# A change to a kernel

A Trainium2 kernel in raw Bass. Each change is traced through the code before it is run; then its result is given, and at the end why.

## The inputs

From the reference program:

~~~python
kernel_name = 'mk_flamingo_gated_d4_seqx_r8_8ae23c'
~~~

The reference program's inputs, by name, type and shape:

~~~text
x: float32 [128, 64, 128]
ctx_1024: float32 [128, 64, 128]
mask_BxS_ik0: int32 [128, 64]
mask_Bx1xSxS2_ik1: int32 [128, 1, 64, 64]
mask_BxS2_ik1: int32 [128, 64]
g_xattn: float32 [4]
g_ffn: float32 [4]
L0_xattn_igate_w: float32 [8, 384]
L0_xattn_igate_b: float32 [8]
L0_xattn_fgate_w: float32 [8, 384]
L0_xattn_fgate_b: float32 [8]
L0_xattn_norm_w: float32 [128]
L0_ffn_w1_w: float32 [512, 128]
L0_ffn_w1_s: float32 [512]
L0_ffn_w2_w: float32 [512, 128]
L0_ffn_w2_s: float32 [512]
L0_ffn_h1_w: float32 [512, 512]
L0_ffn_h1_s: float32 [512]
L0_ffn_h2_w: float32 [512, 512]
L0_ffn_h2_s: float32 [512]
L0_ffn_w3_w: float32 [128, 512]
L0_ffn_w3_s: float32 [128]
L1_xattn_wq: float32 [128, 128]
L1_xattn_bq: float32 [128]
L1_xattn_wk: float32 [128, 128]
L1_xattn_bk: float32 [128]
L1_xattn_wv: float32 [128, 128]
L1_xattn_bv: float32 [128]
L1_xattn_wo: float32 [128, 128]
L1_xattn_bo: float32 [128]
L1_ffn_w_gate: float32 [384, 128]
L1_ffn_w_up: float32 [384, 128]
L1_ffn_w_down: float32 [128, 384]
L2_xattn_W_out: float32 [128, 128]
L2_xattn_b_out: float32 [128]
L2_ffn_Wg: float32 [8, 128, 128]
L2_ffn_Wu: float32 [8, 128, 128]
L2_ffn_Wd: float32 [8, 128, 128]
L2_ffn_Wr: float32 [128, 8]
L2_ffn_temperature: float32 [1]
L3_xattn_Wq_w: float32 [128, 128]
L3_xattn_Wq_b: float32 [128]
L3_xattn_Wk_w: float32 [128, 128]
L3_xattn_Wk_b: float32 [128]
L3_ffn_wqkv: float32 [2, 128, 1536]
L3_ffn_q_scale: float32 [2, 64]
L3_ffn_k_scale: float32 [2, 64]
L3_ffn_wo: float32 [2, 512, 128]
L3_ffn_ln_g: float32 [2, 128]
L3_ffn_ln_b: float32 [2, 128]
L3_ffn_w1: float32 [2, 128, 682]
L3_ffn_b1: float32 [2, 682]
L3_ffn_w2: float32 [2, 341, 128]
L3_ffn_b2: float32 [2, 128]
~~~

## The kernel

This version passes the check below. Parts that the changes do not touch are left out, as marked.

~~~python
from contextlib import ExitStack
import numpy as np
import concourse.bass as bass
from concourse import mybir
F32 = mybir.dt.float32
BF16 = mybir.dt.bfloat16
I32 = mybir.dt.int32
I16 = mybir.dt.int16
ALU = mybir.AluOpType
ACT = mybir.ActivationFunctionType
AX = mybir.AxisListType.X
P = 128
S = 64
NB = 128
NT = NB * S // P
PAIRS = NT // 2
CH = 512
NCH = NB * S // CH
CHUNK_PAIRS = NCH // 2
TPC = CH // P
# ... lines 21 to 24 left out
class Stage:
# ... lines 26 to 34 left out
    def sb(self, name, shape, dt=F32):
        return self.stack.enter_context(self.nc.sbuf_tensor(f"{self.name}_{name}", list(shape), dt))
# ... lines 37 to 47 left out
def at(it, j, lag, work, pairs=PAIRS):
# ... lines 49 to 52 left out
    for it in (-1, 0):
# ... lines 54 to 58 left out
    for it in (pairs - 1, pairs):
# ... lines 60 to 63 left out
def done(it, j, back=0):
    return it * 4 + j + 1 + BEFORE - back
def ahead(it, j, more):
    later = done(it, j, -more)
    return min(later, NT + BEFORE) if isinstance(it, int) else later
def at4(it, j, lag, work, quads=QUADS):
    quad, j = it + (j + lag) // 4, (j + lag) % 4
    if not isinstance(quad, int) or 0 <= quad < quads:
        work(quad, j)
def steps4(eng, step, quads=QUADS):
    for it in (-1, 0):
# ... lines 75 to 79 left out
    for it in (quads - 1, quads):
# ... lines 81 to 150 left out
def gated_memory(nc, m, d):
    H, W = 8, 16
    KW = H * S
    with Stage(nc, "gates") as st:
# ... lines 155 to 160 left out
        bank = [m.A[j][:, 0:CH].rearrange("p (t k) -> p t k", t=TPC) for j in range(2)]
# ... lines 162 to 248 left out
    with Stage(nc, "memory") as st:
# ... lines 250 to 256 left out
        names = ("ctx_in ctx2_in normed_x turned copied keys_apart a_apart values_apart scored z_done max_done"
                 " shifted exped weighted c_turned c_copied mixed floor_in floored den_abs den_max den_eps den_inv"
# ... lines 259 to 262 left out
        with nc.Block() as block:
# ... lines 264 to 297 left out
            def _(dve):
# ... lines 299 to 301 left out
                def shift(it, j):
# ... lines 303 to 308 left out
                    dve.tensor_tensor(dmat[j][:], z, spread_heads(top[j][:], S), ALU.subtract)\
                       .then_inc(e["shifted"][j], 1)
                    dve.tensor_tensor(low[j][:], top[j][:], m.fsum[:, it * 2 + j, :], ALU.add)\
                       .then_inc(e["floor_in"][j], 1)
                def weigh(it, j):
                    dve.wait_ge(e["exped"][j], past(it + 1))
                    dve.wait_ge(e["scored"][j], past(it + 1))
                    dve.tensor_tensor(dmat[j][:], per_head(m.A[j][:, CH:CH + KW], H, S), dmat[j][:], ALU.mult)\
                       .then_inc(e["weighted"][j], 1)
                def outputs(it, j):
# ... lines 319 to 332 left out
                def step(it, j):
                    at(it, j, -1, weigh)
                    at(it, j, 2, norm_x)
                    at(it, j, -2, outputs)
# ... lines 337 to 339 left out
            def _(act):
                def copy_x(it, j):
                    act.wait_ge(turned[j], past(it + 1))
                    act.wait_ge(e["scored"][j], past(it))
                    act.activation(qT[j][:], m.A[j][:, CH:CH + P], ACT.Copy, scale=float(W) ** -0.5).then_inc(copied[j], 1)
                def exps(it, j):
                    act.wait_ge(e["shifted"][j], past(it + 1))
# ... lines 347 to 349 left out
                def copy_c(it, j):
                    act.wait_ge(e["c_turned"][j], past(it + 1))
                    act.wait_ge(e["mixed"][j], past(it))
                    act.copy(cT[j][:], m.B[j][:, CH:CH + KW].rearrange("p (g q) -> p g q", q=P))\
                       .then_inc(e["c_copied"][j], 1)
                def step(it, j):
                    at(it, j, -1, copy_c)
                    at(it, j, 1, copy_x)
                    at(it, j, 0, exps)
                steps(act, step)
            @block.tensor
            def _(pe):
                def turn_x(it, j):
                    pe.wait_ge(normed_x[j], past(it + 1))
                    pe.wait_ge(e["weighted"][j], past(it))
                    pe.transpose(m.A[j][:, CH:CH + P], xn[j][:], m.ident[:]).then_inc(turned[j], 1)
                def decays(it, j):
                    pe.wait_ge(e["a_apart"][j], past(it + 1))
                    pe.wait_ge(e["shifted"][j], past(it))
# ... lines 369 to 371 left out
                def scores(it, j):
                    pe.wait_ge(copied[j], past(it + 1))
                    pe.wait_ge(e["keys_apart"][j], past(it + 1))
                    for n in range(0, H, 2):
                        for b in range(2):
                            last = pe.matmul(m.A[j][b * S:b * S + S, CH + n * S:CH + (n + 2) * S],
                                             qT[j][:, b * S:b * S + S], kx[j][:, b, n:n + 2], start=True, stop=True)
                    last.then_inc(e["scored"][j], 1)
                def turn_c(it, j):
# ... lines 381 to 383 left out
                    for g in range(H // 2):
                        last = pe.transpose(m.B[j][:, CH + g * P:CH + g * P + P], c[:, g * P:g * P + P], m.ident[:])
                    last.then_inc(e["c_turned"][j], 1)
                def mix(it, j):
# ... lines 388 to 397 left out
                def step(it, j):
# ... lines 399 to 402 left out
                    at(it, j, -1, mix)
                steps(pe, step)
    with Stage(nc, "headnorm") as st:
# ... lines 406 to 409 left out
        names = "sums averaged centered squared summed spread root inverted normed_h weighted added"
        n = {name: st.sem2(name) for name in names.split()}
        with nc.Block() as block:
# ... lines 413 to 420 left out
            def _(dve):
# ... lines 422 to 429 left out
                def variance(it, j):
                    dve.wait_ge(n["squared"][j], past(it + 1))
                    dve.wait_ge(n["root"][j], past(it))
# ... lines 433 to 435 left out
                def invert(it, j):
                    dve.wait_ge(n["root"][j], past(it + 1))
                    dve.reciprocal(mean[j][:], mean[j][:]).then_inc(n["inverted"][j], 1)
                def update(it, j):
                    xs = m.X[:, bass.ds(it * 8 + 4 * j, TPC), :]
                    dve.wait_ge(n["weighted"][j], past(it + 1))
                    dve.tensor_tensor(xs, xs, out[j][:], ALU.add).then_inc(n["added"][j], 1)
                    dve.wait_ge(n["added"][j], past(it + 1))
# ... lines 444 to 454 left out
            def _(act):
# ... lines 456 to 459 left out
                def root(it, j):
                    act.wait_ge(n["spread"][j], past(it + 1))
                    act.activation(mean[j][:], var[j][:], ACT.Sqrt).then_inc(n["root"][j], 1)
                def step(it, j):
                    at(it, j, 0, root, CHUNK_PAIRS)
# ... lines 465 to 467 left out
            def _(pool):
                pool.wait_ge(scaled, 1)
                with pool.Fori(0, CHUNK_PAIRS) as it:
                    for j in range(2):
                        pool.wait_ge(n["inverted"][j], past(it + 1))
                        pool.wait_ge(n["added"][j], past(it))
# ... lines 474 to 482 left out
def feature_major(nc, m, name, dst, router=None, prefetch=()):
    with Stage(nc, name) as st:
# ... lines 485 to 488 left out
        bank = [m.A[j][:, 0:CH].rearrange("p (t k) -> p t k", t=TPC) for j in range(2)]
# ... lines 490 to 550 left out
def add_tiles(dve, m, added, count, it, first, y):
    xs = m.X[:, bass.ds(first, TPC), :]
    dve.tensor_tensor(xs, xs, y, ALU.add).then_inc(added, 1)
    dve.wait_ge(added, past(count))
# ... lines 555 to 557 left out
def l0_ffn(nc, m, d, own):
# ... lines 559 to 568 left out
    with Stage(nc, "l0f") as st:
        gate, hid, mid, y = (st.two(n, [P, F, CH]) for n in ("gate", "hid", "mid", "y"))
# ... lines 571 to 573 left out
        down, scaled_y, added = st.sem2("down"), st.sem2("scaled_y"), st.sem2("added")
        banks = [m.A[0][:, 0:CH], m.A[0][:, CH:2 * CH], m.B[0][:, 0:CH], m.B[0][:, CH:2 * CH]], \
                [m.A[1][:, 0:CH], m.A[1][:, CH:2 * CH], m.B[1][:, 0:CH], m.B[1][:, CH:2 * CH]]
        with nc.Block() as block:
# ... lines 578 to 621 left out
            def _(dve):
                dve.tensor_scalar(s3[:], s3[:], m.tanh_g[:, 4:5], None, ALU.mult).then_inc(scaled, 1)
                dve.wait_ge(scaled, 1)
                with dve.Fori(0, NCH // 2) as it:
# ... lines 626 to 630 left out
                    for j in range(2):
# ... lines 632 to 636 left out
                        add_tiles(dve, m, added[j], it + 1, it, it * 8 + 4 * j, z)
def l2_ffn(nc, m, d, own):
    E = 8
# ... lines 640 to 642 left out
    mix = own.enter_context(nc.sbuf_tensor("l2f_mix", [P, NT, E], F32))
# ... lines 644 to 654 left out
    feature_major(nc, m, "l2f_turn", xnT, router=(wr, mix),
                  prefetch=[(wg[:], d["l2f_wg"]), (wu[:], d["l2f_wu"]), (wd[:], d["l2f_wd"])])
    with Stage(nc, "route") as st:
# ... lines 658 to 662 left out
        with nc.Block() as block:
            @block.vector
            def _(dve):
# ... lines 666 to 671 left out
                then(dve.tensor_scalar(flat(mix), flat(mix), temp[:], None, ALU.mult))
# ... lines 673 to 703 left out
                dve.tensor_tensor(mix[:], w[:], spread_heads(total[:], E), ALU.mult)
            @block.scalar
            def _(act):
                act.wait_ge(step, 2)
                act.activation(inh[:], mix[:], ACT.Exp, scale=-1.0).then_inc(exped, 1)
# ... lines 709 to 711 left out
    with Stage(nc, "l2f") as st:
        gate, hid = st.two("gate", [P, 2, CH]), st.two("hid", [P, 2, CH])
        up, silued, hidden, down = (st.sem2(n) for n in ("up", "silued", "hidden", "down"))
        added = [st.counter(f"added{j}", TPC + 1) for j in range(2)]
        def used(experts):
            return (experts + 1) * TPC + 1
        bank = lambda j, e, n: (m.A, m.B)[e % 2][j][:, n * CH:n * CH + CH]
        with nc.Block() as block:
# ... lines 720 to 731 left out
            def _(pe):
                def expand(it, e, j):
                    x = xnT[:, bass.ds(it * 8 + 4 * j, TPC), :]
                    pe.wait_ge(added[j], used(it * E + e - 1))
# ... lines 736 to 761 left out
            def _(dve):
# ... lines 763 to 766 left out
                def add(it, e, j):
                    dve.wait_ge(down[j], past(it * E + e + 1))
                    dve.wait_ge(added[j], used(it * E + e))
                    for t in range(TPC):
                        tile = it * 8 + 4 * j + t
                        dve.scalar_tensor_tensor(m.X[:, tile, :], bank(j, e, 0)[:, t * P:t * P + P],
                                                 mix[:, tile, e:e + 1], m.X[:, tile, :],
                                                 ALU.mult, ALU.add).then_inc(added[j], 1)
                def measure(it, j):
                    dve.wait_ge(added[j], used(it * E + E))
# ... lines 777 to 792 left out
def attention16(nc, m, d, name, projected, gate_at):
    H, W = 16, 8
    E, R = 4, 4
    G = H // 2
    NW = 2 * (W + 1)
    with Stage(nc, name) as st:
# ... lines 799 to 801 left out
        if projected:
# ... lines 803 to 822 left out
        (normed_x, moved, turned, v_made, copied, q_made, k_set, q_set, spread, values, scored, max_done, shifted, exped, p_turned,
         p_copied, mixed, inverted, o_done, o_turned, o_copied, out_done, updated, added) = (
            st.counter(n, BEFORE) for n in (
                "normed_x", "moved", "turned", "v_made", "copied", "q_made", "k_set", "q_set", "spread", "values", "scored", "max_done",
                "shifted", "exped", "p_turned", "p_copied", "mixed", "inverted", "o_done", "o_turned", "o_copied",
                "out_done", "updated", "added"))
# ... lines 829 to 831 left out
        turned_p, mixes, inputs = m.B[0], m.B[1][:, 0:CH], m.B[1][:, CH:2 * CH]
        out = mixes[:, 0:G * NW].rearrange("p (h w) -> p h w", h=H)
        if projected:
            turned_o, y_out = mixes[:, G * NW:G * NW + P], inputs[:, P:2 * P]
        else:
            turned_o, y_out = inputs[:, P:2 * P], inputs[:, 2 * P:3 * P]
        x_in, k_out, v_out = inputs[:, 0:P], inputs[:, P:2 * P], inputs[:, 2 * P:3 * P]
        n_masked = 2 + 7 * projected
        with nc.Block() as block:
            @block.sync
            def _(sp):
                for tile, src in loads:
                    sp.dma_start(tile, src).then_inc(loaded, 16)
                def load_ctx(it, j):
                    t = it * 4 + j
                    sp.wait_ge(v_made if projected else spread, done(it, j, 4))
                    sp.dma_start(ctxT[j][:], d["ctxT"][t]).then_inc(ctx_in[j], 16)
                    if not projected:
# ... lines 850 to 857 left out
            def _(pool):
# ... lines 859 to 861 left out
                def spread_k(it, j):
                    if projected:
# ... lines 864 to 867 left out
                    k = (kT[j % 2] if projected else ctxT[j])[:].rearrange("p (b k) -> p b k", b=2)
# ... lines 869 to 885 left out
                def step(it, j):
                    at4(it, j, 1, spread_k)
                    if not projected:
# ... lines 889 to 892 left out
            def _(dve):
# ... lines 894 to 896 left out
                def shift(it, j):
# ... lines 898 to 901 left out
                    dve.tensor_tensor(prob[j % 2][:].rearrange("p (r e) k -> p r e k", r=R), s_heads,
                                      top[j % 2][:, :, :, None].broadcast_to([P, R, E, S]), ALU.subtract)\
                       .then_inc(shifted, 1)
                def outputs(it, j):
# ... lines 906 to 911 left out
                def update(it, j):
                    t = it * 4 + j
                    dve.wait_ge(out_done, done(it, j))
                    dve.wait_ge(moved, done(it, j))
                    if projected:
                        dve.wait_ge(q_set, ahead(it, j, 5))
                    dve.scalar_tensor_tensor(m.X[:, t, :], y_out, m.tanh_g[:, gate_at:gate_at + 1], m.X[:, t, :],
                                             ALU.mult, ALU.add).then_inc(added, 1)
                def measure(it, j):
                    t = it * 4 + j
                    dve.wait_ge(added, done(it, j))
                    dve.bn_stats(m.S6[:, t, :], m.X[:, t, :])
                if projected:
# ... lines 925 to 927 left out
                if projected:
# ... lines 929 to 931 left out
                if projected:
# ... lines 933 to 939 left out
                def step(it, j):
                    if projected:
                        at4(it, j, -4, update)
                    at4(it, j, 0, shift)
                    if not projected:
                        at4(it, j, -3, update)
                    at4(it, j, -2, outputs)
                    at4(it, j, -4 if projected else -3, measure)
# ... lines 948 to 950 left out
            def _(act):
                def copy_o(it, j):
                    act.wait_ge(o_turned, done(it, j))
                    if not projected:
                        act.wait_ge(turned, ahead(it, j, 5))
                    act.wait_ge(out_done, done(it, j, 2))
                    act.copy(oT[j % 2][:], turned_o).then_inc(o_copied, 1)
                def copy_p(it, j):
                    act.wait_ge(p_turned, done(it, j))
                    act.wait_ge(mixed, done(it, j, 2))
                    act.copy(pT[j % 2][:].rearrange("p g q -> p (g q)"), turned_p[:]).then_inc(p_copied, 1)
# ... lines 962 to 975 left out
                def exps(it, j):
                    by = scale[:, bass.ds(it * 4 + j, 1)] if projected else float(P) ** -0.5
                    act.wait_ge(shifted, done(it, j))
                    act.activation(prob[j % 2][:], prob[j % 2][:], ACT.Exp, scale=by).then_inc(exped, 1)
                def set_q(it, j):
                    act.wait_ge(q_made if projected else turned, done(it, j))
                    act.wait_ge(scored, done(it, j, 2))
                    if projected:
                        act.wait_ge(out_done, done(it, j, 5) if not isinstance(it, int) else max(done(it, j, 5), BEFORE))
# ... lines 985 to 990 left out
                def step(it, j):
                    at4(it, j, -3, copy_o)
                    if not projected:
                        at4(it, j, 2, set_q)
                    at4(it, j, -1, copy_p)
                    if projected:
# ... lines 997 to 999 left out
                    at4(it, j, 0, exps)
                    if projected:
# ... lines 1002 to 1004 left out
            def _(pe):
                def scores(it, j):
                    pe.wait_ge(shifted, done(it, j, 1))
                    if not projected:
# ... lines 1009 to 1013 left out
                    for r in range(R):
                        for b in range(2):
                            rows_of, c = slice(r * 32, r * 32 + 32), slice(b * S, b * S + S)
                            last = pe.matmul(s[c, r], qT[j % 2][rows_of, c], kx[j % 2][rows_of, b],
                                             start=projected, stop=True)
                    last.then_inc(scored, 1)
                def turn_o(it, j):
                    pe.wait_ge(o_done, done(it, j))
                    if not projected:
                        pe.wait_ge(added, done(it, j, 1))
                        pe.wait_ge(q_set, ahead(it, j, 4))
                    pe.transpose(turned_o, o[j % 2][:], m.ident[:]).then_inc(o_turned, 1)
                def turn_p(it, j):
                    pe.wait_ge(exped, done(it, j))
                    pe.wait_ge(p_copied, done(it, j, 1))
# ... lines 1029 to 1032 left out
                def turn_x(it, j):
                    pe.wait_ge(normed_x, done(it, j))
                    pe.wait_ge(q_set, done(it, j, 1))
                    pe.wait_ge(added, done(it, j, 6) if not isinstance(it, int) else max(done(it, j, 6), BEFORE))
# ... lines 1037 to 1050 left out
                def mix(it, j):
                    pe.wait_ge(values, done(it, j))
                    pe.wait_ge(o_copied if projected else o_done, done(it, j, 1))
                    pe.wait_ge(p_copied, done(it, j))
# ... lines 1055 to 1060 left out
                def project_o(it, j):
                    pe.wait_ge(o_copied, done(it, j))
                    pe.wait_ge(values if projected else q_set, ahead(it, j, 5))
                    pe.wait_ge(added, done(it, j, 1))
                    pe.matmul(y_out, oT[j % 2][:], wo[:], start=True, stop=True).then_inc(out_done, 1)
                pe.wait_ge(loaded, 16 * len(loads))
                last = pe.matmul(x_in, m.ones_row[:], bo[:], start=True, stop=not projected)
                if projected:
# ... lines 1069 to 1073 left out
                def step(it, j):
                    at4(it, j, 0, scores)
                    at4(it, j, -3, turn_o)
                    if not projected:
                        at4(it, j, 2, turn_x)
                    at4(it, j, -1, turn_p)
                    if projected:
                        at4(it, j, 2, turn_x)
                        at4(it, j, 2, make_kv)
                    at4(it, j, -2, mix)
                    if projected:
# ... lines 1085 to 1091 left out
def l3_xattn(nc, m, d, own):
    with Stage(nc, "l3x") as st:
# ... lines 1094 to 1105 left out
        (ctx_in, normed_x, turned, copied, proj, q_set, scored, times, plus, max_done, exped,
         p_turned, p_copied, mixed, inverted, gated, added) = (
            st.sem2(n) for n in ("ctx_in", "normed_x", "turned", "copied", "proj", "q_set", "scored",
                                 "times", "plus", "max_done", "exped", "p_turned", "p_copied", "mixed",
                                 "inverted", "gated", "added"))
        with nc.Block() as block:
# ... lines 1112 to 1127 left out
            def _(dve):
# ... lines 1129 to 1145 left out
                def update(it, j):
# ... lines 1147 to 1149 left out
                    dve.scalar_tensor_tensor(m.X[:, t, :], m.B[j][:, 2 * P:3 * P], inv[j][:], m.X[:, t, :],
                                             ALU.mult, ALU.add).then_inc(added[j], 1)
                def measure(it, j):
                    dve.wait_ge(added[j], past(it + 1))
# ... lines 1154 to 1168 left out
            def _(act):
# ... lines 1170 to 1178 left out
                def exps(it, j):
# ... lines 1180 to 1187 left out
                def copy_p(it, j):
                    act.wait_ge(p_turned[j], past(it + 1))
                    act.wait_ge(mixed[j], past(it))
                    act.copy(pT[j][:], m.B[j][:, CH:CH + P]).then_inc(p_copied[j], 1)
                act.wait_ge(loaded, 16 * len(loads))
                act.wait_ge(zeroed, 2)
                def step(it, j):
                    at(it, j, 1, set_qk)
                    at(it, j, -1, copy_p)
                    at(it, j, 2, copy_x)
                    at(it, j, 0, exps)
                steps(act, step)
            @block.tensor
            def _(pe):
# ... lines 1202 to 1205 left out
                def project(it, j):
# ... lines 1207 to 1210 left out
                def scores(it, j):
                    pe.wait_ge(q_set[j], past(it + 1))
                    pe.wait_ge(added[j], past(it))
# ... lines 1214 to 1217 left out
                def turn_p(it, j):
                    pe.wait_ge(exped[j], past(it + 1))
                    pe.transpose(m.B[j][:, CH:CH + P], prob[j][:], m.ident[:]).then_inc(p_turned[j], 1)
                def mix(it, j):
                    pe.wait_ge(p_copied[j], past(it + 1))
# ... lines 1223 to 1226 left out
                def step(it, j):
                    at(it, j, 1, project)
                    at(it, j, 0, scores)
                    at(it, j, -1, turn_p)
                    at(it, j, 2, turn_x)
                    at(it, j, -1, mix)
# ... lines 1233 to 1249 left out
def l1_ffn(nc, m, d, own):
# ... lines 1251 to 1262 left out
    banks = [[r[j][:, h * CH:h * CH + CH] for r in (m.A, m.B) for h in range(2)] for j in range(2)]
# ... lines 1264 to 1315 left out
    with Stage(nc, "l1f_x") as st:
# ... lines 1317 to 1319 left out
        bank = [m.A[j][:, 0:CH].rearrange("p (t k) -> p t k", t=TPC) for j in range(2)]
# ... lines 1321 to 1378 left out
    def tokens(t, o, it):
        return t[:, o, bass.ds(it * CH, CH)]
    def done(c, o):
        return c * F + o + 1 + F
# ... lines 1383 to 1398 left out
    with Stage(nc, "l1f_ug") as st:
        ur, gr, sig, h = (st.sb(n, [P, F, CH]) for n in ("ur", "gr", "sig", "h"))
# ... lines 1401 to 1486 left out
    with Stage(nc, "l1f_h") as st:
        sig, h, hr, prod = (st.sb(n, [P, F, CH]) for n in ("sig", "h", "hr", "prod"))
# ... lines 1489 to 1551 left out
    with Stage(nc, "l1f_down") as st:
        prod, oq = st.two("prod", [P, F, CH]), st.two("oq", [P, F, CH])
        multiplied, rounded, quantized, down, added = (
            st.sem2(n) for n in ("multiplied", "rounded", "quantized", "down", "added"))
        with nc.Block() as block:
            @block.vector
            def _(dve):
# ... lines 1559 to 1567 left out
                def update(it, j):
                    xs = m.X[:, bass.ds(it * 8 + 4 * j, TPC), :]
                    dve.wait_ge(down[j], past(it + 1))
                    dve.scalar_tensor_tensor(xs, banks[j][0].rearrange("p (t w) -> p t w", t=TPC), m.tanh_g[:, 5:6], xs,
                                             ALU.mult, ALU.add).then_inc(added[j], 1)
                    dve.wait_ge(added[j], past(it + 1))
                    for t in range(TPC):
                        dve.bn_stats(m.S6[:, it * 8 + 4 * j + t, :], m.X[:, it * 8 + 4 * j + t, :])
                def step(it, j):
                    at(it, j, 1, multiply, CHUNK_PAIRS)
                    at(it, j, 0, quantize, CHUNK_PAIRS)
                    at(it, j, -1, update, CHUNK_PAIRS)
                steps(dve, step, CHUNK_PAIRS)
            @block.scalar
            def _(act):
                def scale_and_round(it, j):
                    act.wait_ge(down[j], past(it))
                    for o in range(F):
                        act.wait_ge(multiplied[j], past(it * F + o + 1))
                        act.activation(oq[j][:, o], prod[j][:, o], ACT.Identity, scale=col(O_F), bias=rnd[:])\
                           .then_inc(rounded[j], 1)
                def step(it, j):
                    at(it, j, 1, scale_and_round, CHUNK_PAIRS)
                steps(act, step, CHUNK_PAIRS)
            @block.tensor
            def _(pe):
                def contract(it, j):
                    pe.wait_ge(quantized[j], past(it + 1))
                    pe.wait_ge(added[j], past(it))
                    for t in range(TPC):
                        for o in range(F):
                            last = pe.matmul(banks[j][0][:, t * P:t * P + P], oq[j][:, o, t * P:t * P + P],
                                             wT[:, 2 * F + o], start=(o == 0), stop=(o == F - 1))
                    last.then_inc(down[j], 1)
                def step(it, j):
                    at(it, j, 0, contract, CHUNK_PAIRS)
                steps(pe, step, CHUNK_PAIRS)
HEADS3, W3 = 8, 64
INNER = HEADS3 * W3
HID3 = int(P * 4 * 2 / 3)
PARTS3 = [(n, min(P, HID3 - n)) for n in range(0, HID3, P)]
def local_attention(nc, m, d, y, layer):
    G = HEADS3 // 2
    with Stage(nc, f"la{layer}") as st:
        wq, wk, wv = (st.sb(n, [P, INNER]) for n in ("wq", "wk", "wv"))
        wo = st.sb("wo", [P, G, P])
        cos, sin = st.sb("cos", [P, 2, W3]), st.sb("sin", [P, 2, W3])
        by, by_swapped = st.sb("by", [P, 2, W3]), st.sb("by_swapped", [P, 2, W3])
        loads = [(wq, d["l3f_wq"][layer]), (wk, d["l3f_wk"][layer]), (wv, d["l3f_wv"][layer]),
                 (wo, d["l3f_wo"][layer]), (cos, d["c_cos"]), (sin, d["c_sin"]), (by, d["l3f_scale"][layer]),
                 (by_swapped, d["l3f_scale_swapped"][layer])]
        hs, hT = ([st.sb(f"{n}{j}", [P, P]) for j in range(4)] for n in ("hs", "hT"))
        sq, scaled, turned, sines = (st.two(n, [P, 2, INNER]) for n in ("sq", "scaled", "turned", "sines"))
        length, rlen = st.two("length", [P, 2 * HEADS3]), st.two("rlen", [P, 2 * HEADS3])
        error = st.two("error", [P, 2 * HEADS3])
        qkT = st.two("qkT", [P, 2, G, P])
        vd = [st.sb(f"vd{j}", [P, 2, G, W3 + 1]) for j in range(4)]
        prob, pT = st.two("prob", [P, G, 2, S]), st.two("pT", [P, G, P])
        top, inv = st.two("top", [P, 2, G]), st.two("inv", [P, 2, G])
        o, oT = st.two("o", [P, INNER]), st.two("oT", [P, G, P])
        loaded, ready, ones_set, tiles_free, lengths_seen = (
            st.sem(n) for n in ("loaded", "ready", "ones_set", "tiles_free", "lengths_seen"))
        h_in = [st.sem(f"h_in{j}") for j in range(4)]
        (h_turned, h_copied, qk_made, squared, summed, floored, logged, rooted, root_squared, unit_made, factor_made,
         refined, scaled_qk, cosed, sined,
         rotated, qk_turned, q_copied, qk_copied, v_made, v_kept, scored, max_done, shifted, exped, p_turned, p_copied, mixed,
         inverted, o_done, o_turned, o_copied, out_done, added) = (
            st.counter(n, BEFORE) for n in (
                "h_turned", "h_copied", "qk_made", "squared", "summed", "floored", "logged", "rooted",
                "root_squared", "unit_made", "factor_made", "refined",
                "scaled_qk", "cosed", "sined", "rotated", "qk_turned", "q_copied", "qk_copied", "v_made", "v_kept", "scored",
                "max_done", "shifted", "exped", "p_turned", "p_copied", "mixed", "inverted", "o_done", "o_turned",
                "o_copied", "out_done", "added"))
        made, keyed, tried, used = m.A[0], m.A[1], m.B[0], m.B[1]
        banks = lambda x: x[:].rearrange("p (u c) -> p u c", u=2)
# ... lines 1643 to 1649 stand in the diff
        lo, hi = slice(0, W3 // 2), slice(W3 // 2, W3)
        along = lambda w: sin[:, :, None, w].broadcast_to([P, 2, HEADS3, W3 // 2])
        with nc.Block() as block:
            @block.sync
            def _(sp):
                for tile, src in loads:
                    sp.dma_start(tile[:], src).then_inc(loaded, 16)
                def shift_in(it, j):
                    t = it * 4 + j
                    sp.wait_ge(h_turned, done(it, j, 4))
                    sp.dma_start(hs[j][:, 0:S], y[:, t, 0:S]).then_inc(h_in[j], 16)
                    for b in range(0, P, S):
                        sp.dma_start(hs[j][b + 1:b + S, S:P], y[b:b + S - 1, t, S:P]).then_inc(h_in[j], 16)
                sp.wait_ge(ones_set, 8)
                def step(it, j):
                    at4(it, j, 4, shift_in)
                steps4(sp, step)
            @block.scalar
            def _(act):
                def copy_qk(it, j):
                    act.wait_ge(qk_turned, done(it, j))
                    act.wait_ge(scored, done(it, j, 2))
                    act.copy(qkT[j % 2][:, 0].rearrange("p g q -> p (g q)"), keyed[:, 0:CH]).then_inc(q_copied, 1)
                    act.copy(qkT[j % 2][:, 1].rearrange("p g q -> p (g q)"), keyed[:, CH:2 * CH])\
                        .then_inc(qk_copied, 1)
                def root(it, j):
                    act.wait_ge(floored, done(it, j))
                    act.wait_ge(scaled_qk, done(it, j, 2))
                    act.activation(rlen[j % 2][:], length[j % 2][:], ACT.Ln, scale=65536.0).then_inc(logged, 1)
                    act.wait_ge(logged, done(it, j))
                    act.activation(rlen[j % 2][:], rlen[j % 2][:], ACT.Exp, scale=-0.5).then_inc(rooted, 1)
                def copy_p(it, j):
                    act.wait_ge(p_turned, done(it, j))
                    act.wait_ge(mixed, done(it, j, 2))
                    act.copy(pT[j % 2][:].rearrange("p (n g) q -> p n (g q)", n=2), turned_p).then_inc(p_copied, 1)
                def copy_o(it, j):
                    act.wait_ge(o_turned, done(it, j))
                    act.wait_ge(out_done, done(it, j, 2))
                    act.copy(oT[j % 2][:].rearrange("p g q -> p (g q)"), turned_o).then_inc(o_copied, 1)
                def exps(it, j):
                    act.wait_ge(shifted, done(it, j))
                    act.activation(prob[j % 2][:], prob[j % 2][:], ACT.Exp, scale=8.0).then_inc(exped, 1)
                def values(it, j):
                    act.wait_ge(v_made, done(it, j))
                    act.wait_ge(mixed, done(it, j, 4))
                    act.copy(vd[j][:, :, :, 0:W3], made_v.rearrange("p (b g w) -> p b g w", b=2, g=G))\
                       .then_inc(v_kept, 1)
                def copy_h(it, j):
                    act.wait_ge(h_turned, done(it, j))
                    act.wait_ge(v_made, done(it, j, 4))
                    act.copy(hT[j][:], turned_h).then_inc(h_copied, 1)
                def squares(it, j):
                    act.wait_ge(qk_made, done(it, j))
                    act.wait_ge(summed, done(it, j, 2))
                    act.activation(sq[j % 2][:].rearrange("p n c -> p (n c)"), made[:], ACT.Square).then_inc(squared, 1)
# ... lines 1705 to 1718 stand in the diff
                def cosines(it, j):
                    dve.wait_ge(squared, done(it, j))
                    dve.wait_ge(scaled_qk, done(it, j, 2))
                    dve.tensor_tensor(heads(turned[j % 2][:]), made_heads,
                                      cos[:, :, None, :].broadcast_to([P, 2, HEADS3, W3]), ALU.mult)\
                       .then_inc(cosed, 1)
                def sine_terms(it, j):
                    z = heads(sines[j % 2][:])
                    dve.wait_ge(rotated, done(it, j, 2))
                    dve.tensor_tensor(z[:, :, :, lo], made_heads[:, :, :, hi], along(lo), ALU.mult)
                    dve.tensor_tensor(z[:, :, :, hi], made_heads[:, :, :, lo], along(hi), ALU.mult).then_inc(sined, 1)
                def lengths(it, j):
                    dve.wait_ge(squared, done(it, j))
                    dve.wait_ge(refined, done(it, j, 2))
                    dve.tensor_reduce(length[j % 2][:], sq[j % 2][:].rearrange("p n (h w) -> p (n h) w", h=HEADS3), AX,
                                      ALU.add).then_inc(summed, 1)
                def shift(it, j):
                    dve.wait_ge(scored, done(it, j))
                    dve.tensor_reduce(top[j % 2][:], sim, AX, ALU.max).then_inc(max_done, 1)
                    dve.wait_ge(max_done, done(it, j))
                    dve.wait_ge(p_turned, done(it, j, 2))
                    dve.tensor_tensor(prob[j % 2][:].rearrange("p g u k -> p u g k"), sim,
                                      top[j % 2][:, :, :, None].broadcast_to([P, 2, G, S]), ALU.subtract)\
                       .then_inc(shifted, 1)
                def add(it, j):
                    t = it * 4 + j
                    dve.wait_ge(out_done, done(it, j))
# ... lines 1746 to 1751 stand in the diff
                    dve.tensor_tensor(o[j % 2][:].rearrange("p (g u w) -> p u g w", g=G, u=2), out[:, :, :, 0:W3],
                                      inv[j % 2][:, :, :, None].broadcast_to([P, 2, G, W3]), ALU.mult)\
                       .then_inc(o_done, 1)
                for j in range(4):
                    dve.memset(hs[j][:], 0.0).then_inc(ones_set, 1)
                    dve.memset(vd[j][:, :, :, W3:W3 + 1], 1.0).then_inc(ones_set, 1)
                dve.wait_ge(loaded, 16 * len(loads))
                dve.scalar_tensor_tensor(cos[:], cos[:], 256.0, by[:], ALU.mult, ALU.mult).then_inc(ready, 1)
                dve.scalar_tensor_tensor(sin[:], sin[:], 256.0, by_swapped[:], ALU.mult, ALU.mult).then_inc(ready, 1)
# ... lines 1761 to 1771 stand in the diff
                def refine(it, j):
                    x, r, e = length[j % 2][:], rlen[j % 2][:], error[j % 2][:]
                    pool.wait_ge(rooted, done(it, j))
                    pool.tensor_tensor(e, r, r, ALU.mult).then_inc(root_squared, 1)
                    pool.wait_ge(root_squared, done(it, j))
                    pool.tensor_tensor(e, e, x, ALU.mult).then_inc(unit_made, 1)
                    pool.wait_ge(unit_made, done(it, j))
                    pool.sem_inc(lengths_seen, 1)
                    pool.tensor_scalar(e, e, -32768.0, 1.5, ALU.mult, ALU.add).then_inc(factor_made, 1)
                    pool.wait_ge(factor_made, done(it, j))
                    pool.tensor_tensor(r, r, e, ALU.mult).then_inc(refined, 1)
                def scale(it, j):
                    by_head = lambda x: x[j % 2][:].rearrange("p n (h w) -> p (n h) w", h=HEADS3)
                    pool.wait_ge(refined, done(it, j))
                    pool.wait_ge(rotated, done(it, j))
                    pool.wait_ge(qk_turned, done(it, j, 2))
                    pool.tensor_tensor(by_head(scaled), by_head(turned), spread_heads(rlen[j % 2][:], W3), ALU.mult)\
                        .then_inc(scaled_qk, 1)
                def rotate(it, j):
                    pool.wait_ge(cosed, done(it, j))
                    pool.wait_ge(sined, done(it, j))
                    pool.tensor_tensor(turned[j % 2][:], turned[j % 2][:], sines[j % 2][:], ALU.add)\
                        .then_inc(rotated, 1)
                def floor(it, j):
                    pool.wait_ge(summed, done(it, j))
                    pool.sem_inc(lengths_seen, 1)
                    pool.tensor_scalar(length[j % 2][:], length[j % 2][:], 3e38, 1e-24, ALU.min, ALU.max)\
                        .then_inc(floored, 1)
                def step(it, j):
                    at4(it, j, 1, refine)
                    at4(it, j, 1, scale)
                    at4(it, j, 2, rotate)
                    at4(it, j, 2, floor)
                steps4(pool, step)
            @block.tensor
            def _(pe):
                def turn_qk(it, j):
                    pe.wait_ge(scaled_qk, done(it, j))
                    pe.wait_ge(v_kept, done(it, j))
                    pe.wait_ge(h_copied, ahead(it, j, 3))
                    for n in range(2):
                        for g in range(G):
                            last = pe.transpose(keyed[:, n * CH + g * P:n * CH + g * P + P],
                                                scaled[j % 2][:, n, g * P:g * P + P], m.ident[:])
# ... lines 1816 to 1821 stand in the diff
                    last.then_inc(p_turned, 1)
                def turn_o(it, j):
                    pe.wait_ge(o_done, done(it, j))
                    for g in range(G):
                        last = pe.transpose(turned_o[:, g * P:g * P + P], o[j % 2][:, g * P:g * P + P], m.ident[:])
                    last.then_inc(o_turned, 1)
                def make_qk(it, j):
                    pe.wait_ge(h_copied, done(it, j))
                    pe.wait_ge(sined, done(it, j, 1))
# ... lines 1831 to 1837 stand in the diff
                    pe.matmul(banks(tried)[:, 1, 0:G * S], m.ident_bf[:], repeat_heads(m.causal_bf[:], G),
                              start=True, stop=False)
                    for g in range(G):
                        for b in range(2):
                            for u in range(2):
                                r, c = slice(u * S, u * S + S), slice(b * S, b * S + S)
                                last = pe.matmul(sim[c, u, g], qkT[j % 2][r, 0, g, c], qkT[j % 2][r, 1, g, c],
                                                 start=False, stop=(g == G - 1))
                    last.then_inc(scored, 1)
                def project(it, j):
                    pe.wait_ge(o_copied, done(it, j))
                    for g in range(G):
                        last = pe.matmul(projected, oT[j % 2][:, g], wo[:, g], start=(g == 0), stop=(g == G - 1))
                    last.then_inc(out_done, 1)
                def turn_h(it, j):
                    pe.wait_ge(h_in[j], it * 48 + 48)
                    pe.wait_ge(qk_copied, done(it, j, 4))
                    pe.wait_ge(h_copied, done(it, j, 1))
                    pe.transpose(turned_h, hs[j][:], m.ident[:]).then_inc(h_turned, 1)
                def make_v(it, j):
                    pe.wait_ge(q_copied, done(it, j, 1))
                    for b in range(2):
                        for u in range(2):
                            last = pe.matmul(made_v[u * S:u * S + S, b * G * W3:(b + 1) * G * W3],
                                             hT[j][:, b * S:b * S + S],
                                             wv[:].rearrange("p (g u w) -> p g u w", g=G, u=2)[:, :, u],
                                             start=True, stop=True)
# ... lines 1865 to 1871 stand in the diff
                        for b in range(2):
                            for u in range(2):
                                r, c = slice(u * S, u * S + S), slice(b * S, b * S + S)
                                last = pe.matmul(out[c, u, g], pT[j % 2][r, g, c], vd[j][r, b, g],
                                                 start=True, stop=True)
                    last.then_inc(mixed, 1)
                pe.wait_ge(loaded, 16 * len(loads))
# ... lines 1879 to 1892 stand in the diff
        F = len(PARTS3)
        w1, w2 = st.sb("w1", [P, 2 * HID3]), st.sb("w2", [P, F, P])
        b1, b2 = st.sb("b1", [P, 2, F]), st.sb("b2", [1, P])
        lg, lb = st.sb("lg", [P, 1]), st.sb("lb", [P, 1])
        loads = [(w1, "l3f_w1"), (w2, "l3f_w2"), (b1, "l3f_b1"), (b2, "l3f_b2"), (lg, "l3f_lg"), (lb, "l3f_lb")]
        half_power = st.sb("half_power", [P, TPC])
        h, hT = st.two("h", [P, TPC, P]), st.two("hT", [P, CH])
        stats = st.two("stats", [P, TPC, 6])
        mean, delta, var, rstd = (st.two(n, [P, TPC]) for n in ("mean", "delta", "var", "rstd"))
        gate, hid = st.two("gate", [P, F, CH]), st.two("hid", [P, F, CH])
        loaded, ready = st.sem("loaded"), st.sem("ready")
        (moved, h_set, stat, parts, terms, aggregated, rooted, normed_h, turned, copied, up, gelued, hidden, down, added) = (
            st.sem2(n) for n in ("moved", "h_set", "stat", "parts", "terms", "aggregated", "rooted", "normed_h", "turned",
                                 "copied", "up", "gelued", "hidden", "down", "added"))
        A0, A1 = [x[:, 0:CH] for x in m.A], [x[:, CH:2 * CH] for x in m.A]
        B0, B1 = [x[:, 0:CH] for x in m.B], [x[:, CH:2 * CH] for x in m.B]
        up_bank = lambda j, o: (A0, A1)[o % 2][j]
        gate_bank = lambda j, o: (B0, B1)[o % 2][j]
        with nc.Block() as block:
            @block.sync
            def _(sp):
                for tile, src in loads:
                    sp.dma_start(tile[:], d[src][layer]).then_inc(loaded, 16)
            @block.vector
            def _(dve):
                def shift_in(it, j):
                    ty = y[:, bass.ds(it * 8 + 4 * j, TPC), :]
                    dve.wait_ge(turned[j], past(it))
                    dve.tensor_copy(h[j][:, :, 0:S], ty[:, :, 0:S])
                    dve.wait_ge(moved[j], past(it + 1))
                    dve.tensor_copy(h[j][:, :, S:P], A0[j][:, 0:TPC * S].rearrange("p (t w) -> p t w", t=TPC))\
                       .then_inc(h_set[j], 1)
                def moments(it, j):
                    dve.wait_ge(h_set[j], past(it + 1))
                    for t in range(TPC):
                        last = dve.bn_stats(stats[j][:, t], h[j][:, t])
                    last.then_inc(stat[j], 1)
                    dve.wait_ge(stat[j], past(it + 1))
                    mean_e, m2_e, mean_o, m2_o = (stats[j][:, :, k] for k in (1, 2, 4, 5))
                    dve.wait_ge(normed_h[j], past(it))
                    dve.tensor_tensor(mean[j][:], mean_e, mean_o, ALU.add)
                    dve.tensor_tensor(delta[j][:], mean_e, mean_o, ALU.subtract)
                    dve.tensor_tensor(var[j][:], m2_e, m2_o, ALU.add).then_inc(parts[j], 1)
                    dve.wait_ge(parts[j], past(it + 1))
                    dve.tensor_scalar(mean[j][:], mean[j][:], 0.5, None, ALU.mult)
                    dve.scalar_tensor_tensor(delta[j][:], delta[j][:], 0.25, delta[j][:], ALU.mult, ALU.mult)
                    dve.tensor_scalar(var[j][:], var[j][:], 1.0 / P, 1e-5, ALU.mult, ALU.add).then_inc(terms[j], 1)
                    dve.wait_ge(terms[j], past(it + 1))
                    dve.tensor_tensor(var[j][:], var[j][:], delta[j][:], ALU.add).then_inc(aggregated[j], 1)
                def normalize(it, j):
                    dve.wait_ge(rooted[j], past(it + 1))
                    for t in range(TPC):
                        last = dve.tensor_scalar(h[j][:, t], h[j][:, t], mean[j][:, t:t + 1], rstd[j][:, t:t + 1],
                                                 ALU.subtract, ALU.mult)
                    last.then_inc(normed_h[j], 1)
                def products(it, j, some):
                    dve.wait_ge(down[j], past(it))
                    for o in some:
                        k = PARTS3[o][1]
                        dve.wait_ge(gelued[j], past(it * F + o + 1))
                        dve.scalar_tensor_tensor(hid[j][0:k, o], up_bank(j, o)[0:k], b1[0:k, 0, o:o + 1],
                                                 gate[j][0:k, o], ALU.add, ALU.mult).then_inc(hidden[j], 1)
                def add(it, j):
                    dve.wait_ge(down[j], past(it + 1))
                    ty = y[:, bass.ds(it * 8 + 4 * j, TPC), :]
                    dve.tensor_tensor(ty, ty, A1[j].rearrange("p (t w) -> p t w", t=TPC), ALU.add)\
                       .then_inc(added[j], 1)
                dve.wait_ge(loaded, 16 * len(loads))
                def step(it, j):
                    at(it, j, -2, add, CHUNK_PAIRS)
                    at(it, j, 1, shift_in, CHUNK_PAIRS)
                    at(it, j, 1, moments, CHUNK_PAIRS)
                    at(it, j, 0, lambda it, j: products(it, j, (0,)), CHUNK_PAIRS)
                    at(it, j, 1, normalize, CHUNK_PAIRS)
                    at(it, j, 0, lambda it, j: products(it, j, range(1, F)), CHUNK_PAIRS)
# ... lines 1968 to 1994 left out
            def _(pe):
# ... lines 1996 to 2004 left out
                def expand(it, j):
                    pe.wait_ge(copied[j], past(it + 1))
                    pe.wait_ge(added[j], past(it))
# ... lines 2008 to 2048 left out
class Memory:
    def __init__(self, nc, ctx):
        def sb(name, shape, dt=F32):
            return ctx.enter_context(nc.sbuf_tensor(name, list(shape), dt))
# ... lines 2053 to 2069 left out
        self.B = [ctx.enter_context(nc.psum_tensor(f"B{j}", [P, 1024], F32)) for j in range(2)]
# ... lines 2071 to 2122 left out
    both = lambda t: np.ascontiguousarray(np.tile(np.stack([t * scale, t / scale], axis=1), (2, 1, 1)).astype(f))
# ... lines 2124 to 2199 left out
~~~

## The check

Each version is built for the chip and then run in the instruction-level simulator with its race detector on. The run must end, and the outputs must be finite and agree with the reference within bounds. A version can fail by a data race, a semaphore race, a deadlock, NaN or inf, wrong values, a read of memory that it has not written, or a refusal by the build. The simulator fills memory that was never written with NaN and refuses most reads of bytes that still belong to an earlier tile. The race detector takes semaphore waits and drains, with what follows from them, as order. Queue order serves between TensorE's matmuls and transposes, except in the row-tile case below; on another engine it does not order a compute instruction's write after an earlier compute instruction's read, whatever the distance. It also counts as data races, when nothing orders them, two engines on one PSUM bank and 32-partition quadrant, reads included; two matmuls from different row tiles of one tiling mode into one bank and quadrant; and two Pool instructions in which different Q7 cores both read or both write the same 16 partitions, the cores being counted from each operand's start partition. A wait on an engine's compute instruction covers its earlier compute instructions. Most reads of SBUF or PSUM bytes last written under another tensor's name are refused, padding included.

## Change 1, to the kernel above

~~~diff
--- before.py
+++ after.py
@@ -1643,7 +1643,7 @@
         sim = banks(tried)[:, :, 0:G * S].rearrange("p u (g k) -> p u g k", g=G)
         turned_p = banks(tried)[:, :, G * S:CH]
         out = banks(used)[:, :, 0:G * (W3 + 1)].rearrange("p u (g w) -> p u g w", g=G)
-        turned_o, projected = used[:, 0:CH], used[:, CH:CH + P]
+        turned_o, projected = used[:, 0:CH], used[:, 2 * CH - P:2 * CH]
         turned_h, made_v = keyed[:, CH:CH + P], keyed[:, 0:CH]
         heads = lambda x: x.rearrange("p n (h w) -> p n h w", h=HEADS3)
         made_heads = made[:].rearrange("p (n h w) -> p n h w", n=2, h=HEADS3)
@@ -1705,14 +1705,14 @@
                 act.preload_act_table_set("natural_log_exp_and_others")
                 act.wait_ge(ones_set, 8)
                 def step(it, j):
+                    at4(it, j, 1, root)
                     at4(it, j, 0, copy_qk)
-                    at4(it, j, -1, copy_p)
-                    at4(it, j, -2, copy_o)
+                    at4(it, j, -2, copy_p)
+                    at4(it, j, -1, exps)
+                    at4(it, j, -3, copy_o)
                     at4(it, j, 4, copy_h)
                     at4(it, j, 1, values)
-                    at4(it, j, 0, exps)
                     at4(it, j, 3, squares)
-                    at4(it, j, 2, root)
                 steps4(act, step)
             @block.vector
             def _(dve):
@@ -1746,6 +1746,7 @@
                     dve.tensor_tensor(y[:, t, :], y[:, t, :], projected, ALU.add).then_inc(added, 1)
                 def outputs(it, j):
                     dve.wait_ge(mixed, done(it, j))
+                    dve.wait_ge(out_done, done(it, j, 1))
                     dve.reciprocal(inv[j % 2][:], out[:, :, :, W3]).then_inc(inverted, 1)
                     dve.wait_ge(inverted, done(it, j))
                     dve.wait_ge(o_turned, done(it, j, 2))
@@ -1761,11 +1762,11 @@
                 dve.wait_ge(ready, 2)
                 def step(it, j):
                     at4(it, j, 2, cosines)
+                    at4(it, j, -3, outputs)
                     at4(it, j, 2, sine_terms)
                     at4(it, j, 0, shift)
-                    at4(it, j, -2, add)
+                    at4(it, j, -4, add)
                     at4(it, j, 2, lengths)
-                    at4(it, j, -1, outputs)
                 steps4(dve, step)
             @block.gpsimd
             def _(pool):
@@ -1816,6 +1817,7 @@
                     last.then_inc(qk_turned, 1)
                 def turn_p(it, j):
                     pe.wait_ge(exped, done(it, j))
+                    pe.wait_ge(shifted, ahead(it, j, 1))
                     for g in range(G):
                         last = pe.transpose(turned_p[:, g // 2, g % 2 * P:g % 2 * P + P],
                                             prob[j % 2][:, g].rearrange("p u k -> p (u k)"), m.ident[:])
@@ -1831,7 +1833,8 @@
                     pe.matmul(made[:, 0:CH], hT[j][:], wq[:], start=True, stop=True)
                     pe.matmul(made[:, CH:2 * CH], hT[j][:], wk[:], start=True, stop=True).then_inc(qk_made, 1)
                 def scores(it, j):
-                    pe.wait_ge(p_copied, done(it, j, 1))
+                    pe.wait_ge(p_copied, done(it, j, 2))
+                    pe.wait_ge(shifted, done(it, j, 1))
                     pe.matmul(banks(tried)[:, 0, 0:G * S], m.ident_bf[:], repeat_heads(m.causal_bf[:], G),
                               start=True, stop=False)
                     pe.wait_ge(qk_copied, done(it, j))
@@ -1865,7 +1868,8 @@
                     last.then_inc(v_made, 1)
                 def mix(it, j):
                     pe.wait_ge(v_kept, done(it, j))
-                    pe.wait_ge(added, done(it, j, 1))
+                    pe.wait_ge(added, done(it, j, 2))
+                    pe.wait_ge(o_copied, done(it, j, 1))
                     pe.wait_ge(p_copied, done(it, j))
                     pe.sem_inc(tiles_free, 1)
                     for g in range(G):
@@ -1879,14 +1883,14 @@
                 pe.wait_ge(ones_set, 8)
                 def step(it, j):
                     at4(it, j, 0, turn_qk)
-                    at4(it, j, -1, turn_p)
-                    at4(it, j, -2, turn_o)
+                    at4(it, j, -2, turn_p)
                     at4(it, j, 1, make_v)
+                    at4(it, j, -3, turn_o)
                     at4(it, j, 4, turn_h)
                     at4(it, j, 0, scores)
-                    at4(it, j, -2, project)
                     at4(it, j, 3, make_qk)
-                    at4(it, j, -1, mix)
+                    at4(it, j, -2, mix)
+                    at4(it, j, -3, project)
                 steps4(pe, step)
 def gated_gelu(nc, m, d, y, layer):
     with Stage(nc, f"gg{layer}") as st:
~~~

### Trace

1. The hunks in order.
 - `projected` moves from `used[:, 512:640]` to `used[:, 896:1024]` (B[1], second bank).
 - ACT step: `root` goes from lag 2 to lag 1 and first, `copy_p` to -2, `exps` to -1, `copy_o` to -3.
 - `outputs` gains a wait on `out_done` of the previous tile.
 - DVE step: `outputs` to -3 and between `cosines` and `sine_terms`, `add` to -4.
 - `turn_p` gains `shifted` one tile ahead.
 - `scores` waits for `p_copied` two back and `shifted` one back, in place of `p_copied` one back.
 - `mix` waits for `added` two back and `o_copied` one back, in place of `added` one back.
 - PE step: `turn_p` and `mix` to -2, `turn_o` and `project` to -3, `project` last.

2. Geometry. G=4, S=64, W3=64. `sim` is columns 0:256 of both banks of `tried`; `turned_p` is 256:512 of both. `out` is columns 0:260 of both banks of `used`; `turned_o` is bank 0 whole; `projected` is now columns 384:512 of bank 1. It no longer overlaps `out`, whose last column in that bank is 259. It is in bounds and inside one bank.

3. Bank 1 of `used`: can `add` read while `mix` writes? PE step i issues mix(i-2), then project(i-3). So project(t-1) follows mix(t), and add(t-1), which waits for `out_done` of t-1, begins after mix(t) has finished. The next writer, mix(t+1), waits for `added` of t-1. For t=5: mix(5), project(4), add(4), mix(6). No overlap remains. Next, outputs(t) waits for `mixed` of t and `out_done` of t-1, so project(t-1) is not writing bank 1 while `out` is read. This is the job of the new wait.

4. Bank 0 of `used`. turn_o(t) overwrites `out` after `o_done` of t, which covers the reciprocal and the multiply. copy_o(t) reads bank 0; add(t-1) may run then, but in bank 1. mix(t+1) waits for `o_copied` of t. outputs(t+1) comes after mix(t+1), so ACT and DVE never share bank 0. project(t) needs `o_copied` of t and writes bank 1; add(t-1) has ended because mix(t+1), ahead on PE, waited for it.

5. Do the written-bits break? project(t-1) starts with `start=(g == 0)`, which clears bits over bank 1, not data. The `out` values of t stay readable, and every `mix` matmul is a complete group with `start=True, stop=True`. Nothing is issued between the four `project` matmuls. Row tiles: `mix` with u=1 uses rows 64:128 into bank 1, u=0 rows 0:64 into bank 0, so the two row tiles do not share a bank. `project` has K=128, M=128, another tiling mode that is not one of the 64-row tiles; `scores` already puts a full matmul and 64-row ones into one bank under queue order. The columns differ as well.

6. `tried`. At step i: turn_p(i-2), scores(i). turn_p(u) waits for `shifted` of u+1, so shift(u+1), the only pending `sim` reader, has ended. scores(u+1), earlier on PE, waited for `p_copied` of u-1, so copy_p(u-1) is out of these banks too. scores(u+2) waits for `p_copied` of u and `shifted` of u+1. shift(u+2) needs `scored` of u+2, thus copy_p(u) has ended: ACT and DVE do not meet. The transposes of turn_p come before the `start=True, stop=False` mask matmul, never inside the group. At the end turn_p(NT-1) asks `ahead`, clamped to NT+BEFORE, which the last shift gives. In the Fori the tile is two steps behind, so the unclamped value stays within NT.

7. Buffers of two under the longer pipeline.
 - `prob`: shift(t) waits for `p_turned` of t-2, and that turn waited for `exped`.
 - `pT`: `mixed` of t-2. `o`: `o_turned` of t-2. `oT`: `out_done` of t-2. `qkT`: `scored` of t-2.
 - `inv` is written by DVE after a DVE read at t-2. The wait on `out_done` of t-1 implies `o_copied`, `o_turned`, and `o_done` of t-1, which covers that read.
 - `top`: scores(t) waits for `shifted` of t-1, which covers the read at t-2.
 - `vd` has four: values(t) waits for `mixed` of t-4, given at PE step t-2, one step before values(t) at ACT step t-1.

8. `root` at lag 1. It writes `rlen` after `scaled_qk` of t-2. `length` is overwritten by lengths(t+2) only after `refined` of t, later than `rooted`. `error`: refine(t) waits for `rooted` of t, which waited for `scaled_qk` of t-2, after `refined` of t-2. These hold. The functions are unchanged, so the table set is too.

9. `outputs` now stands between `cosines` and `sine_terms`. sine_terms(t) reads `made` without its own wait on `squared`; cosines(t) ahead on the queue holds it, so ACT's square has ended. make_qk(t+1) waits for `sined` of t, which covers the cosines read. `keyed` keeps its waits: `v_kept`, `h_copied` three ahead, `q_copied`, `qk_copied`.

10. Deadlock, middle step i.
 - ACT root(i+1) needs floor(i+1), Pool step i-1. copy_qk(i) needs turn_qk(i), first on PE, whose inputs come from steps i-1.
 - PE turn_p(i-2): exps(i-2) is at ACT step i-1, shift(i-1) at DVE step i-1.
 - make_v(i+1) needs `q_copied` of i. turn_o(i-3) needs outputs(i-3) in DVE step i, which needs mix(i-3), project(i-4) from PE step i-1, behind cosines(i+2) on `squared` from ACT step i-1 and `scaled_qk` of i from Pool step i-1.
 - scores(i): copy_p(i-2) needs turn_p(i-2), already issued. make_qk(i+3): `sined` of i+2 after rotate(i), Pool step i-2.
 - mix(i-2): add(i-4) follows shift(i), which needs scores(i), earlier on PE; copy_o(i-3) follows exps(i-1), needing shift(i-1) only, and turn_o(i-3), earlier on PE.
 - Pool refine(i+1) needs root(i+1), first on ACT. lengths(i+2) needs refine(i), Pool step i-1. squares(i+3) needs make_qk(i+3) and lengths(i+1).
 No cycle.

11. Ends. The first trips: mix(0) asks `added` at BEFORE-1 and `o_copied` at BEFORE; outputs(0) asks `out_done` at BEFORE, all offered by `counter(n, BEFORE)`. turn_p(0) at step 2 needs shift(1) of step 1. Last: lag -4 at quad QUADS gives quad QUADS-1 for every j, so add(NT-1) is issued. At step NT+1 mix(NT-1) needs add(NT-3), in that DVE step. The printed heads of `steps4` cover quads -1 to QUADS; its Fori bounds are left out.

12. Weighing. No fault turned up. The riskiest new access is the DVE read of `projected` in the bank that `mix` writes; project's place after `mix` together with `added` two back closes it. Next is the 64-row to full-array order in that bank, which is of different tiling modes. The forecast is that it passes.

Verdict before the run: it passes the check (chance of passing: 88 in 100).

### Result

The version failed with a data race.

~~~text
PsumBankConflict: PSUM bank conflict (core 0): PE WRITE(B1) and the earlier DVE READ(B1) both use PSUM bank 7, partitions 0-31, and nothing orders them: the earlier instruction is DVE instruction #5018 and engine PE is only synchronized with DVE instructions through #5017.
Prior Instruction I-12113 : DVE TensorTensor wait:S[la0_out_done]>=67 out=[dt.float32@l3f_y_set+7936:[[8192, 128], [1, 128]]] in=[dt.float32@l3f_y_set+7936:[[8192, 128], [1, 128]], dt.float32@B1_set+896:[[1024, 128], [1, 128]]] op=AluOpType.add  update:S[la0_added]++1
Current Instruction I-13422 :  PE Matmult wait:S[la0_o_copied]>=68 out=[dt.float32@B1_set+896:[[1024, 128], [1, 128]]] in=[dt.float32@la0_wo_set:[[512, 128], [1, 128]], dt.float32@la0_oT1_set:[[512, 128], [1, 128]]] start_tensor_calc=True stop_tensor_calc=False tile_size=(128, 128) tile_position=(0, 0) 
~~~

## Trying a fix

The DVE line adds at y column 7936 = 62 * 128 and waits for `out_done` 67 = 62 + 1 + BEFORE, so BEFORE is 4 and it is add(62). The PE line waits for `o_copied` 68: project(63), its g=0 matmul, writing the same B1 columns from 896. Synchronization through #5017 stops just before that add, #5018. NT is 64. Inside the loop mix(t+1) precedes project(t) on PE and waits for `added` of t-1. After the last tile there is no mix(64), and mix(63) asks only for add(61). The change from `done(it, j, 1)` to `done(it, j, 2)` in `mix` set this off. A repair must order add(t-1) before project(t); waiting in `project` keeps mix's slack. turn_p(63) similarly lacks scores(64), but mix(62), earlier on PE, waited for copy_p(62).

~~~diff
--- before.py
+++ after.py
@@ -1850,4 +1850,5 @@
                 def project(it, j):
                     pe.wait_ge(o_copied, done(it, j))
+                    pe.wait_ge(added, done(it, j, 1))
                     for g in range(G):
                         last = pe.matmul(projected, oT[j % 2][:, g], wo[:, g], start=(g == 0), stop=(g == G - 1))
~~~

project(63) now waits for `added` of 62, so add(62) has left the bank. For earlier tiles mix(t+1) already asked the same count, so no new dependence arises there. At the end add(62) needs project(62), one PE step earlier, and outputs(63), which needs mix(63) and that same project: no cycle. add(t) follows project(t), so the uncounted increment comes after the wait. The first tile asks BEFORE. A hidden fault in a later block is the remaining risk. Chance of passing: 93 in 100.

The patched version passed the check.

The run bears out the cause and clears the rest of the check; the patched version was not run on a chip. It cures the fault, keeps every line of the change and gives up no overlap inside the loop, where `mix` already asked as much. With `project` last, one count back in `mix` would deadlock, since that add needs a later `project`. `add` placed before `outputs` on DVE would also give the order; that was not run.

## Why change 1 failed

The deciding rule is that two engines on one PSUM bank and quadrant need an order, whichever columns they touch. Here the columns are even the same: project(63) writes the bytes that add(62) reads, so the write also has to come after that read. The PSUM page of the Trainium skill calls simultaneous access a hardware error. Before the change, mix(63) asked for add(62) and stood ahead of project(63). Whether a chip would overlap them was not run: add(62) is next on DVE after outputs(63), while project(63) first needs four transposes and an ACT copy, so a collision is possible but unlikely.

The trace in hindsight. Step 4 went wrong. It says add(t-1) "has ended because mix(t+1), ahead on PE, waited for it", which holds only while mix(t+1) exists. Step 3 tried only t=5, then concluded "No overlap remains". Step 11 looked at the ends, but asked whether the waited counts are reached and whether every tile is issued, not which guard vanishes when `mix` stops one step before `project`.

The printed guard in `at4`, `0 <= quad < quads`, would have shown it. At step 66, `at4(it, j, -2, mix)` gives quad 16 of 16 and issues nothing, while `at4(it, j, -3, project)` gives tile 63. Its `o_copied` wait leads back to outputs(63), and the new DVE order puts that ahead of add(62). Step 6 leans in the same way on scores(u+1), which is not issued for the last tile; its result stands there because mix(62), ahead of turn_p(63) on PE, waited for copy_p(62). Step 12 repeated the error by naming "project's place after `mix` together with `added` two back" as what closes the risk. The patched version puts the wait in `project` itself, where it does not depend on a later tile.

To carry over. When a software pipeline's lags change and a write is ordered only through a later tile's stage earlier in the queue, check the last tile, where that stage is no longer issued. The write then needs an order from its own waits or from what a stage that is still issued before it has waited for.
